# Second-layer cross-attention repacked for array tiles: block-masked K, zero-padded V kept in two resident tiles, per-quadrant value matmuls, and zero-padded expert-bias operands

A Trainium2 kernel in Tile, reviewed for correctness before it was run.

## The reference

~~~python
import numpy as np
import jax
import jax.numpy as jnp
def _softmax(x, axis=-1):
    return jax.nn.softmax(x, axis=axis)
def _gelu(x):
    return jax.nn.gelu(x, approximate=True)
def _silu(x):
    return jax.nn.silu(x)
def _sigmoid(x):
    return jax.nn.sigmoid(x)
def _layernorm(x, axis=-1, eps=1e-05):
    m = jnp.mean(x, axis=axis, keepdims=True)
    v = jnp.var(x, axis=axis, keepdims=True)
    return (x - m) / jnp.sqrt(v + eps)
def _scatter_add(tgt, idx, src, axis=0):
    return tgt.at[idx].add(src)
def _segment_sum(src, seg, n):
    return jax.ops.segment_sum(src, seg, n)
kernel_name = 'mk_flamingo_gated_d2_seqx_r4_137342'
def setup_inputs(seed: int=0):
    np.random.seed(seed)
    _w = jnp.asarray
    def _rec_inputs():
        import jax
        import jax.numpy as jnp
        _rk = jax.random.key(seed)
        x = 7.22e-05 + 1 * jax.random.normal(jax.random.fold_in(_rk, 1), (64, 256, 256), jnp.float32)
        _lenS = 256 - jax.random.randint(jax.random.fold_in(_rk, 7), (64,), 0, max(1, 256 // 4) + 1, jnp.int32)
        _lenS2 = 120 - jax.random.randint(jax.random.fold_in(_rk, 8), (64,), 0, max(1, 120 // 4) + 1, jnp.int32)
        _ctx_1024P = jax.random.normal(jax.random.fold_in(_rk, 11), (64, 16, 256), jnp.float32)
        _ctx_1024c = jax.random.dirichlet(jax.random.fold_in(_rk, 511), 0.3 * jnp.ones((16,), jnp.float32), (64, 120))
        _ctx_1024t = jnp.einsum('bsk,bkd->bsd', _ctx_1024c, _ctx_1024P)
        _ctx_1024t = _ctx_1024t * jax.lax.rsqrt(jnp.mean(jnp.square(_ctx_1024t)) + 1e-12) * 0.953939
        ctx_1024 = 4.13588e-05 + 0.999923 * (_ctx_1024t + 0.3 * jax.random.normal(jax.random.fold_in(_rk, 611), (64, 120, 256), jnp.float32))
        _g = jax.random.normal(jax.random.fold_in(_rk, 9001), (2, 2), jnp.float32)
        _g = jnp.sign(_g) * jnp.maximum(jnp.abs(_g), 1.0) + (_g == 0) * 1.0
        g_xattn = _g[0]
        g_ffn = _g[1]
        return (x, ctx_1024, g_xattn, g_ffn)
    x, ctx_1024, g_xattn, g_ffn = _rec_inputs()
    def _L0_xattn_setup():
        import jax, jax.numpy as jnp
        import numpy as np
        B, NQ, NK = (4, 512, 512)
        QDIM = CDIM = 256
        H, DH = (16, 64)
        SCALE = DH ** (-0.5)
        WSTD = 0.02
        key = jax.random.key(seed)
        ks = jax.random.split(key, 6)
        inner = H * DH
        return {'x': jax.random.normal(ks[0], (B, NQ, QDIM), dtype=jnp.float32), 'context': jax.random.normal(ks[1], (B, NK, CDIM), dtype=jnp.float32), 'Wq': jax.random.normal(ks[2], (inner, QDIM), dtype=jnp.float32) * WSTD, 'Wk': jax.random.normal(ks[3], (inner, CDIM), dtype=jnp.float32) * WSTD, 'Wv': jax.random.normal(ks[4], (inner, CDIM), dtype=jnp.float32) * WSTD, 'Wo': jax.random.normal(ks[5], (QDIM, inner), dtype=jnp.float32) * WSTD, 'bo': jnp.zeros((QDIM,), dtype=jnp.float32)}
    _L0_xattn_all = _L0_xattn_setup()
    _L0_xattn_in = {k: v for k, v in _L0_xattn_all.items() if k in ('Wq', 'Wk', 'Wv', 'Wo', 'bo')}
    del _L0_xattn_all
    def _L0_ffn_setup():
        import jax, jax.numpy as jnp
        import numpy as np
        THRESHOLD = 0.1
        key = jax.random.key(seed)
        k1, k2, k3 = jax.random.split(key, 3)
        B, S, D, E = (4, 1024, 256, 8)
        inputs = jax.random.normal(k1, (B, S, D), dtype=jnp.float32)
        gate_w = jax.random.normal(k2, (D, E), dtype=jnp.float32) * 0.02
        gate_b = jnp.zeros((E,), dtype=jnp.float32)
        expert_w = jax.random.normal(k3, (E, D, D), dtype=jnp.float32) * 0.02
        expert_b = jnp.zeros((E, D), dtype=jnp.float32)
        return {'inputs': inputs, 'gate_w': gate_w, 'gate_b': gate_b, 'expert_w': expert_w, 'expert_b': expert_b}
    _L0_ffn_all = _L0_ffn_setup()
    _L0_ffn_in = {k: v for k, v in _L0_ffn_all.items() if k in ('gate_w', 'gate_b', 'expert_w', 'expert_b')}
    del _L0_ffn_all
    def _L1_xattn_setup():
        import jax, jax.numpy as jnp
        import numpy as np
        B, S, D, H = (4, 512, 256, 16)
        DK = D // H
        key = jax.random.key(seed)
        ks = jax.random.split(key, 8)
        scale = 1.0 / np.sqrt(D)
        return {'q': jax.random.normal(ks[0], (B, S, D), jnp.float32), 'k': jax.random.normal(ks[1], (B, S, D), jnp.float32), 'v': jax.random.normal(ks[2], (B, S, D), jnp.float32), 'wq': jax.random.normal(ks[3], (D, D), jnp.float32) * scale, 'bq': jnp.zeros((D,), jnp.float32), 'wk': jax.random.normal(ks[4], (D, D), jnp.float32) * scale, 'bk': jnp.zeros((D,), jnp.float32), 'wv': jax.random.normal(ks[5], (D, D), jnp.float32) * scale, 'bv': jnp.zeros((D,), jnp.float32), 'wo': jax.random.normal(ks[6], (D, D), jnp.float32) * scale, 'bo': jnp.zeros((D,), jnp.float32)}
    _L1_xattn_all = _L1_xattn_setup()
    _L1_xattn_in = {k: v for k, v in _L1_xattn_all.items() if k in ('wq', 'bq', 'wk', 'bk', 'wv', 'bv', 'wo', 'bo')}
    del _L1_xattn_all
    def _L1_ffn_setup():
        import jax, jax.numpy as jnp
        import numpy as np
        NUM_EXPERTS = 8
        HIDDEN = 256
        INTER = 256
        BATCH = 2
        SEQ = 256
        TOP_K = 2
        SWIGLU_ALPHA = 1.702
        LIMIT = 7.0
        def _grouped_mm(x, w, expert_ids):
            onehot = jax.nn.one_hot(expert_ids, w.shape[0], dtype=x.dtype)
            y_all = jnp.einsum('tk,ekn->etn', x, w)
            return jnp.einsum('te,etn->tn', onehot, y_all)
        def _gpt_oss_swiglu(x):
            gate = jnp.minimum(x[..., ::2], LIMIT)
            up = jnp.clip(x[..., 1::2], -LIMIT, LIMIT)
            glu = gate * jax.nn.sigmoid(gate * SWIGLU_ALPHA)
            return (up + 1.0) * glu
        key = jax.random.key(seed)
        ks = jax.random.split(key, 7)
        hidden_states = jax.random.normal(ks[0], (BATCH, SEQ, HIDDEN), jnp.float32)
        router_indices = jax.random.randint(ks[1], (BATCH * SEQ, TOP_K), 0, NUM_EXPERTS)
        routing_weights = jax.nn.softmax(jax.random.normal(ks[2], (BATCH * SEQ, NUM_EXPERTS), jnp.float32), axis=-1)
        scale = 0.02
        gate_up_proj = jax.random.normal(ks[3], (NUM_EXPERTS, HIDDEN, 2 * INTER), jnp.float32) * scale
        gate_up_proj_bias = jax.random.normal(ks[4], (NUM_EXPERTS, 2 * INTER), jnp.float32) * scale
        down_proj = jax.random.normal(ks[5], (NUM_EXPERTS, INTER, HIDDEN), jnp.float32) * scale
        down_proj_bias = jax.random.normal(ks[6], (NUM_EXPERTS, HIDDEN), jnp.float32) * scale
        return {'hidden_states': hidden_states, 'router_indices': router_indices, 'routing_weights': routing_weights, 'gate_up_proj': gate_up_proj, 'gate_up_proj_bias': gate_up_proj_bias, 'down_proj': down_proj, 'down_proj_bias': down_proj_bias}
    _L1_ffn_all = _L1_ffn_setup()
    _L1_ffn_in = {k: v for k, v in _L1_ffn_all.items() if k in ('router_indices', 'routing_weights', 'gate_up_proj', 'gate_up_proj_bias', 'down_proj', 'down_proj_bias')}
    del _L1_ffn_all
    return {'x': x, 'ctx_1024': ctx_1024, 'g_xattn': g_xattn, 'g_ffn': g_ffn, 'L0_xattn_Wq': _L0_xattn_in['Wq'], 'L0_xattn_Wk': _L0_xattn_in['Wk'], 'L0_xattn_Wv': _L0_xattn_in['Wv'], 'L0_xattn_Wo': _L0_xattn_in['Wo'], 'L0_xattn_bo': _L0_xattn_in['bo'], 'L0_ffn_gate_w': _L0_ffn_in['gate_w'], 'L0_ffn_gate_b': _L0_ffn_in['gate_b'], 'L0_ffn_expert_w': _L0_ffn_in['expert_w'], 'L0_ffn_expert_b': _L0_ffn_in['expert_b'], 'L1_xattn_wq': _L1_xattn_in['wq'], 'L1_xattn_bq': _L1_xattn_in['bq'], 'L1_xattn_wk': _L1_xattn_in['wk'], 'L1_xattn_bk': _L1_xattn_in['bk'], 'L1_xattn_wv': _L1_xattn_in['wv'], 'L1_xattn_bv': _L1_xattn_in['bv'], 'L1_xattn_wo': _L1_xattn_in['wo'], 'L1_xattn_bo': _L1_xattn_in['bo'], 'L1_ffn_router_indices': _L1_ffn_in['router_indices'], 'L1_ffn_routing_weights': _L1_ffn_in['routing_weights'], 'L1_ffn_gate_up_proj': _L1_ffn_in['gate_up_proj'], 'L1_ffn_gate_up_proj_bias': _L1_ffn_in['gate_up_proj_bias'], 'L1_ffn_down_proj': _L1_ffn_in['down_proj'], 'L1_ffn_down_proj_bias': _L1_ffn_in['down_proj_bias']}
def reference(x, ctx_1024, g_xattn, g_ffn, L0_xattn_Wq, L0_xattn_Wk, L0_xattn_Wv, L0_xattn_Wo, L0_xattn_bo, L0_ffn_gate_w, L0_ffn_gate_b, L0_ffn_expert_w, L0_ffn_expert_b, L1_xattn_wq, L1_xattn_bq, L1_xattn_wk, L1_xattn_bk, L1_xattn_wv, L1_xattn_bv, L1_xattn_wo, L1_xattn_bo, L1_ffn_router_indices, L1_ffn_routing_weights, L1_ffn_gate_up_proj, L1_ffn_gate_up_proj_bias, L1_ffn_down_proj, L1_ffn_down_proj_bias):
    import jax
    import jax.numpy as jnp
    def _L0_xattn_ref(x, context, Wq, Wk, Wv, Wo, bo):
        import jax, jax.numpy as jnp
        import numpy as np
        B, NQ, NK = (4, 512, 512)
        QDIM = CDIM = 256
        H, DH = (16, 64)
        SCALE = DH ** (-0.5)
        WSTD = 0.02
        b, nq, _ = x.shape
        nk = context.shape[1]
        q = (x @ Wq.T).reshape(b, nq, H, DH)
        k = (context @ Wk.T).reshape(b, nk, H, DH)
        v = (context @ Wv.T).reshape(b, nk, H, DH)
        sim = jnp.einsum('bihd,bjhd->bhij', q, k) * SCALE
        attn = jax.nn.softmax(sim, axis=-1)
        out = jnp.einsum('bhij,bjhd->bihd', attn, v).reshape(b, nq, H * DH)
        return out @ Wo.T + bo
    def _L0_ffn_ref(inputs, gate_w, gate_b, expert_w, expert_b):
        import jax, jax.numpy as jnp
        import numpy as np
        THRESHOLD = 0.1
        d = inputs.shape[-1]
        x = inputs.reshape(-1, d)
        gate_logits = jax.nn.softmax(x @ gate_w + gate_b, axis=-1)
        selected = (gate_logits >= THRESHOLD).astype(x.dtype)
        weights = gate_logits * selected
        wsum = jnp.sum(weights, axis=-1, keepdims=True)
        weights = weights / jnp.where(wsum == 0, jnp.ones_like(wsum), wsum)
        E = expert_w.shape[0]
        out = jnp.zeros((x.shape[0], expert_w.shape[-1]), dtype=x.dtype)
        for e in range(E):
            out = out + weights[:, e:e + 1] * (x @ expert_w[e] + expert_b[e])
        return out.reshape(*inputs.shape[:-1], out.shape[-1])
    def _L1_xattn_ref(q, k, v, wq, bq, wk, bk, wv, bv, wo, bo):
        import jax, jax.numpy as jnp
        import numpy as np
        B, S, D, H = (4, 512, 256, 16)
        DK = D // H
        b, s, _ = q.shape
        def proj(x, w, bias):
            y = x @ w + bias
            return y.reshape(b, -1, H, DK).transpose(0, 2, 1, 3)
        qh, kh, vh = (proj(q, wq, bq), proj(k, wk, bk), proj(v, wv, bv))
        scores = jnp.einsum('bhqd,bhkd->bhqk', qh, kh) / np.sqrt(DK).astype(jnp.float32)
        attn = jax.nn.softmax(scores, axis=-1)
        out = jnp.einsum('bhqk,bhkd->bhqd', attn, vh)
        out = out.transpose(0, 2, 1, 3).reshape(b, s, D)
        return out @ wo + bo
    def _L1_ffn_ref(hidden_states, router_indices, routing_weights, gate_up_proj, gate_up_proj_bias, down_proj, down_proj_bias):
        import jax, jax.numpy as jnp
        import numpy as np
        NUM_EXPERTS = 8
        HIDDEN = 256
        INTER = 256
        BATCH = 2
        SEQ = 256
        TOP_K = 2
        SWIGLU_ALPHA = 1.702
        LIMIT = 7.0
        def _grouped_mm(x, w, expert_ids):
            onehot = jax.nn.one_hot(expert_ids, w.shape[0], dtype=x.dtype)
            y_all = jnp.einsum('tk,ekn->etn', x, w)
            return jnp.einsum('te,etn->tn', onehot, y_all)
        def _gpt_oss_swiglu(x):
            gate = jnp.minimum(x[..., ::2], LIMIT)
            up = jnp.clip(x[..., 1::2], -LIMIT, LIMIT)
            glu = gate * jax.nn.sigmoid(gate * SWIGLU_ALPHA)
            return (up + 1.0) * glu
        B = hidden_states.shape[0]
        H = hidden_states.shape[-1]
        x = hidden_states.reshape(-1, H)
        M = x.shape[0]
        top_k = router_indices.shape[1]
        num_experts = gate_up_proj.shape[0]
        topk_weights = jnp.take_along_axis(routing_weights, router_indices, axis=1)
        flat_experts = router_indices.reshape(-1)
        sort_idx = jnp.argsort(flat_experts)
        sorted_pos = sort_idx // top_k
        expert_sorted = flat_experts[sort_idx]
        grouped = x[sorted_pos]
        gate_up = _grouped_mm(grouped, gate_up_proj, expert_sorted)
        gate_up = gate_up + gate_up_proj_bias[expert_sorted]
        inter = _gpt_oss_swiglu(gate_up)
        down = _grouped_mm(inter, down_proj, expert_sorted)
        down = down + down_proj_bias[expert_sorted]
        down = down * topk_weights.reshape(-1)[sort_idx][:, None]
        out = jnp.zeros((M, H), x.dtype).at[sorted_pos].add(down)
        return out.reshape(B, -1, H)
    x = x + jnp.tanh(g_xattn[0]) * _L0_xattn_ref(_layernorm(x, axis=-1), ctx_1024, L0_xattn_Wq, L0_xattn_Wk, L0_xattn_Wv, L0_xattn_Wo, L0_xattn_bo)
    x = x + jnp.tanh(g_ffn[0]) * _L0_ffn_ref(_layernorm(x, axis=-1), L0_ffn_gate_w, L0_ffn_gate_b, L0_ffn_expert_w, L0_ffn_expert_b)
    x = x + jnp.tanh(g_xattn[1]) * _L1_xattn_ref(_layernorm(x, axis=-1), ctx_1024, ctx_1024, L1_xattn_wq, L1_xattn_bq, L1_xattn_wk, L1_xattn_bk, L1_xattn_wv, L1_xattn_bv, L1_xattn_wo, L1_xattn_bo)
    x = x + jnp.tanh(g_ffn[1]) * _L1_ffn_ref(_layernorm(x, axis=-1), L1_ffn_router_indices, L1_ffn_routing_weights, L1_ffn_gate_up_proj, L1_ffn_gate_up_proj_bias, L1_ffn_down_proj, L1_ffn_down_proj_bias)
    return x
_drawn_inputs = setup_inputs
def setup_inputs(seed=0):
    import zlib
    import numpy as np
    out = dict(_drawn_inputs(seed))
    spreads = {'g_ffn': (-1.0, 0.6),
     'L0_xattn_bo': (0.0, 0.1),
     'L0_ffn_gate_b': (0.0, 0.272),
     'L0_ffn_expert_b': (0.0, 0.1),
     'L1_xattn_bq': (0.0, 0.417),
     'L1_xattn_bk': (0.0, 2.0),
     'L1_xattn_bv': (0.0, 0.1),
     'L1_xattn_bo': (0.0, 0.1)}
    factors = {'L0_xattn_Wq': 8.0,
     'L0_xattn_Wk': 8.0,
     'L1_ffn_routing_weights': 8.0,
     'L1_ffn_gate_up_proj': 8.0,
     'L1_ffn_gate_up_proj_bias': 8.0,
     'L1_ffn_down_proj': 8.0,
     'L1_ffn_down_proj_bias': 36.08}
    for name, (base, spread) in spreads.items():
        noise = np.random.default_rng([zlib.crc32(name.encode()), seed]).standard_normal(out[name].shape)
        drawn = base * np.exp(spread * noise) if base else spread * noise
        out[name] = jnp.asarray(drawn.astype(out[name].dtype))
    for name, factor in factors.items():
        out[name] = (out[name] * factor).astype(out[name].dtype)
    return out
~~~

## The kernel before

This version passed the check below.

~~~python
from contextlib import ExitStack
import concourse.bass as bass
import concourse.tile as tile
from concourse import mybir
from concourse.masks import make_identity
from concourse._compat import with_exitstack
F32 = mybir.dt.float32
I32 = mybir.dt.int32
AF = mybir.ActivationFunctionType
ALU = mybir.AluOpType
AX = mybir.AxisListType
P = 128
D = 256
NQ = 256
NK = 120
NB = 2
NT = NB * NQ // P
TOK = NB * NQ
CTX = NB * NK
H0, D0 = 16, 64
H1, D1 = 16, 16
NC0 = H0 * D0 // P
NE = 8
VSTEP = P + D1
EPS = 1e-5
THRESHOLD = 0.1
ALPHA = 1.702
LIMIT = 7.0
@with_exitstack
def kernel_body(
    ctx: ExitStack,
    tc: tile.TileContext,
    x,
    ctxT,
    g,
    wqT0,
    wkT0,
    wvT0,
    woT0,
    bo0,
    gate_w,
    gate_b,
    expert_w,
    expert_b,
    wq1,
    bq1,
    wk1,
    bk1,
    wv1,
    bv1,
    wo1,
    bo1,
    ridx,
    rw,
    gu_w,
    gu_b,
    dn_w,
    dn_b,
    out,
    n_groups,
):
    nc = tc.nc
    PSUM = bass.MemoryType.PSUM
    const = ctx.enter_context(tc.tile_pool(name="const", bufs=1))
    wp = ctx.enter_context(tc.tile_pool(name="weights", bufs=1))
    xp = ctx.enter_context(tc.tile_pool(name="x", bufs=3))
    cp = ctx.enter_context(tc.tile_pool(name="ctx", bufs=3))
    lnp = ctx.enter_context(tc.tile_pool(name="ln", bufs=2))
    xnp = ctx.enter_context(tc.tile_pool(name="xn", bufs=1))
    tok2 = ctx.enter_context(tc.tile_pool(name="tok2", bufs=2))
    t4 = ctx.enter_context(tc.tile_pool(name="t4", bufs=4))
    kp = ctx.enter_context(tc.tile_pool(name="k", bufs=2))
    vp = ctx.enter_context(tc.tile_pool(name="v", bufs=2))
    exp_p = ctx.enter_context(tc.tile_pool(name="exp", bufs=4))
    atp = ctx.enter_context(tc.tile_pool(name="attnT", bufs=5))
    aop = ctx.enter_context(tc.tile_pool(name="ao", bufs=1))
    bdp = ctx.enter_context(tc.tile_pool(name="bd", bufs=2))
    sm = ctx.enter_context(tc.tile_pool(name="small", bufs=4))
    ps_s = ctx.enter_context(tc.tile_pool(name="ps_s", bufs=2, space=PSUM))
    ps_t = ctx.enter_context(tc.tile_pool(name="ps_t", bufs=2, space=PSUM))
    ps_m = ctx.enter_context(tc.tile_pool(name="ps_m", bufs=2, space=PSUM))
    def mm_psum():
        return ps_m.tile([P, 512], F32, tag="mm", name="mm")
    def t_psum():
        return ps_t.tile([P, 512], F32, tag="tp", name="tp")
    xv = x.rearrange("(b p c) d -> p b (c d)", p=P, c=NQ // P)
    ov = out.rearrange("(b p c) d -> p b (c d)", p=P, c=NQ // P)
    ctxv = ctxT.rearrange("(k p) n -> p k n", p=P)
    def load_group(gi):
        xt = xp.tile([P, NT, D], F32, tag="x", name="xt")
        nc.sync.dma_start(
            out=xt.rearrange("p (b c) d -> p b (c d)", b=NB),
            in_=xv[:, gi * NB : (gi + 1) * NB, :],
        )
        ct = cp.tile([P, 2, CTX], F32, tag="ct", name="ct")
        nc.sync.dma_start(out=ct, in_=ctxv[:, :, gi * CTX : (gi + 1) * CTX])
        return xt, ct
    first = load_group(0)
    def weight(ap, name, k):
        n = ap.shape[-1]
        t = wp.tile([P, k, n], F32, tag=name, name=name)
        nc.sync.dma_start(out=t, in_=ap.rearrange("(k p) n -> p k n", p=P))
        return t
    def rows(ap, name):
        n = ap.shape[-1]
        t = const.tile([P, n], F32, tag=name, name=name)
        nc.sync.dma_start(out=t, in_=ap.partition_broadcast(P))
        return t
    def plain(ap, name, dtype=F32):
        t = const.tile(list(ap.shape), dtype, tag=name, name=name)
        nc.sync.dma_start(out=t, in_=ap)
        return t
    ident = const.tile([P, P], F32, tag="ident", name="ident")
    make_identity(nc, ident)
    mhalf = const.tile([P, NT], F32, tag="mhalf", name="mhalf")
    nc.gpsimd.memset(mhalf, -0.5)
    wk0_s = weight(wkT0, "wk0", 2)
    wv0_s = weight(wvT0, "wv0", 2)
    wq0_s = weight(wqT0, "wq0", 2)
    g_s = rows(g, "g")
    bo0_s = rows(bo0, "bo0")
    wo0_s = weight(woT0, "wo0", NC0)
    gw_s = weight(gate_w, "gw", 2)
    gb_s = rows(gate_b, "gb")
    ew_s = wp.tile([P, 2, NE, D], F32, tag="ew", name="ew")
    for k in range(2):
        nc.sync.dma_start(
            out=ew_s[:, k], in_=expert_w[:, k * P : (k + 1) * P, :].rearrange("e p n -> p e n")
        )
    eb_s = plain(expert_b, "eb")
    wq1_s = weight(wq1, "wq1", 2)
    wk1_s = weight(wk1, "wk1", 2)
    wv1_s = weight(wv1, "wv1", 2)
    wo1_s = weight(wo1, "wo1", 2)
    bq1_s = plain(bq1, "bq1")
    bk1_s = plain(bk1, "bk1")
    bv1_s = rows(bv1, "bv1")
    bo1_s = rows(bo1, "bo1")
    tg = const.tile([P, 4], F32, tag="tg", name="tg")
    nc.scalar.activation(tg, g_s, AF.Tanh)
    tg_x0, tg_x1, tg_f0, tg_f1 = (tg[:, i : i + 1] for i in range(4))
    nc.vector.tensor_scalar(bo0_s, bo0_s, tg_x0, None, ALU.mult)
    nc.vector.tensor_scalar(bo1_s, bo1_s, tg_x1, None, ALU.mult)
    hmask = const.tile([P, 8], F32, tag="hmask", name="hmask")
    nc.gpsimd.memset(hmask, 1.0)
    nc.gpsimd.affine_select(
        out=hmask, in_=hmask, compare_op=ALU.is_ge, fill=0.0,
        base=0, pattern=[[-D1, 8]], channel_multiplier=1,
    )
    nc.gpsimd.affine_select(
        out=hmask, in_=hmask, compare_op=ALU.is_ge, fill=0.0,
        base=D1 - 1, pattern=[[D1, 8]], channel_multiplier=-1,
    )
    vsp = []
    for i in range(2):
        t = const.tile([NK, 8 * VSTEP], F32, tag=f"vsp{i}", name=f"vsp{i}")
        nc.gpsimd.memset(t, 0.0)
        vsp.append(t)
    def layernorm_T(xt):
        st = lnp.tile([P, NT, 6], F32, tag="st", name="st")
        mv = lnp.tile([P, NT, 2], F32, tag="mv", name="mv")
        for t in range(NT):
            nc.vector.bn_stats(out=st[:, t, :], in_=xt[:, t, :])
            nc.vector.bn_aggr(out=mv[:, t, :], in_=st[:, t, :])
        rstd = lnp.tile([P, NT], F32, tag="rstd", name="rstd")
        nc.gpsimd.tensor_scalar(rstd, mv[:, :, 1], EPS, None, ALU.add)
        nc.gpsimd.tensor_tensor(rstd, rstd, mhalf, ALU.pow)
        xn = xnp.tile([P, NT, D], F32, tag="xn", name="xn")
        for t in range(NT):
            nc.vector.tensor_scalar(
                xn[:, t, :], xt[:, t, :], mv[:, t, 0:1], rstd[:, t : t + 1],
                ALU.subtract, ALU.mult,
            )
        xnT = t4.tile([P, 2, TOK], F32, tag="t4", name="xnT")
        for k in range(2):
            tp = t_psum()
            for t in range(NT):
                nc.tensor.transpose(
                    tp[:, t * P : (t + 1) * P], xn[:, t, k * P : (k + 1) * P], ident
                )
            nc.scalar.copy(xnT[:, k, :], tp)
        return xnT
    def softmax(sp, scale):
        sv = sp[:, :, : 4 * NK].rearrange("p j (c n) -> p j c n", n=NK)
        mx = sm.tile([P, 2, 4], F32, tag="mx", name="mx")
        nc.vector.tensor_reduce(mx, sv, AX.X, ALU.max)
        ex = exp_p.tile([P, 2, 4, NK], F32, tag="ex", name="ex")
        nc.vector.tensor_tensor(
            ex, sv, mx.unsqueeze(3).to_broadcast([P, 2, 4, NK]), ALU.subtract
        )
        nc.scalar.activation(ex, ex, AF.Exp, scale=scale)
        s = sm.tile([P, 2, 4], F32, tag="sum", name="sum")
        nc.vector.tensor_reduce(s, ex, AX.X, ALU.add)
        nc.vector.reciprocal(s, s)
        nc.gpsimd.tensor_tensor(
            ex, ex, s.unsqueeze(3).to_broadcast([P, 2, 4, NK]), ALU.mult
        )
        return ex
    def transposed(exs, c):
        tp = t_psum()
        for j in range(2):
            for t in range(2):
                o = (j * 2 + t) * P
                nc.tensor.transpose(tp[:NK, o : o + P], exs[t][:, j, c, :], ident)
        aT = atp.tile([NK, 2, NQ], F32, tag="aT", name="aT")
        nc.scalar.copy(aT.rearrange("p j n -> p (j n)"), tp[:NK, :])
        return aT
    def project_out(xt, aoT, w, n, gate, gated_bias):
        nc.gpsimd.tensor_tensor(
            xt, xt, gated_bias.unsqueeze(1).to_broadcast([P, NT, D]), ALU.add
        )
        for tt in range(NT // 2):
            ps = mm_psum()
            for i in range(2):
                t = tt * 2 + i
                for c in range(n):
                    nc.tensor.matmul(
                        ps[:, i * D : (i + 1) * D],
                        lhsT=aoT[:, c, t * P : (t + 1) * P],
                        rhs=w[:, c, :],
                        start=(c == 0),
                        stop=(c == n - 1),
                    )
            xs = xt[:, tt * 2 : tt * 2 + 2, :].rearrange("p t d -> p (t d)")
            nc.vector.scalar_tensor_tensor(xs, ps, gate, xs, ALU.mult, ALU.add)
    def context0(ct):
        kT = kp.tile([P, NC0, CTX], F32, tag="kT", name="kT")
        for c2 in range(NC0 // 2):
            ps = mm_psum()
            for i in range(2):
                c = c2 * 2 + i
                for k in range(2):
                    nc.tensor.matmul(
                        ps[:, i * CTX : (i + 1) * CTX],
                        lhsT=wk0_s[:, k, c * P : (c + 1) * P],
                        rhs=ct[:, k, :],
                        start=(k == 0),
                        stop=(k == 1),
                    )
            nc.scalar.copy(
                kT[:, c2 * 2 : c2 * 2 + 2, :].rearrange("p c n -> p (c n)"), ps[:, : 2 * CTX]
            )
        vs = []
        for b in range(NB):
            v = vp.tile([NK, H0 * D0], F32, tag="v0", name="v0")
            for n in range(2):
                ps = mm_psum()
                for k in range(2):
                    nc.tensor.matmul(
                        ps[:NK, :],
                        lhsT=ct[:, k, b * NK : (b + 1) * NK],
                        rhs=wv0_s[:, k, n * 512 : (n + 1) * 512],
                        start=(k == 0),
                        stop=(k == 1),
                    )
                nc.scalar.copy(v[:, n * 512 : (n + 1) * 512], ps[:NK, :])
            vs.append(v)
        return kT, vs
    def attention0(xt, xnT, kT, vs):
        aoT = aop.tile([P, NC0, TOK], F32, tag="ao0", name="ao0")
        nch = NC0 // 2
        def queries(hf):
            qT = tok2.tile([P, nch, TOK], F32, tag="qT", name="qT")
            for ci in range(nch):
                c = hf * nch + ci
                ps = mm_psum()
                for k in range(2):
                    nc.tensor.matmul(
                        ps,
                        lhsT=wq0_s[:, k, c * P : (c + 1) * P],
                        rhs=xnT[:, k, :],
                        start=(k == 0),
                        stop=(k == 1),
                    )
                nc.scalar.copy(qT[:, ci, :], ps)
            return qT
        def scores(hf, b, qT):
            exs = []
            for t in range(2):
                o = b * NQ + t * P
                sp = ps_s.tile([P, 2, 512], F32, tag="sp", name="sp")
                for ci in range(nch):
                    for j in range(2):
                        r = slice(j * D0, (j + 1) * D0)
                        nc.tensor.matmul(
                            sp[:, j, ci * NK : (ci + 1) * NK],
                            lhsT=qT[r, ci, o : o + P],
                            rhs=kT[r, hf * nch + ci, b * NK : (b + 1) * NK],
                            start=True,
                            stop=True,
                        )
                exs.append(softmax(sp, D0**-0.5))
            return exs
        def attend(hf, b, exs):
            for c2 in range(nch // 2):
                aTs = [transposed(exs, c2 * 2 + i) for i in range(2)]
                ps = mm_psum()
                for i in range(2):
                    for j in range(2):
                        h = 2 * (hf * nch + c2 * 2 + i) + j
                        nc.tensor.matmul(
                            ps[j * D0 : (j + 1) * D0, i * NQ : (i + 1) * NQ],
                            lhsT=vs[b][:, h * D0 : (h + 1) * D0],
                            rhs=aTs[i][:, j, :],
                            start=True,
                            stop=True,
                        )
                c = hf * nch + c2 * 2
                nc.scalar.copy(
                    aoT[:, c : c + 2, b * NQ : (b + 1) * NQ],
                    ps.rearrange("p (i n) -> p i n", i=2),
                )
        before = None
        for hf in range(2):
            qT = queries(hf)
            for b in range(NB):
                now = (hf, b, scores(hf, b, qT))
                if before is not None:
                    attend(*before)
                before = now
        attend(*before)
        project_out(xt, aoT, wo0_s, NC0, tg_x0, bo0_s)
    def add_weighted_bias(xt, w, bias):
        tp = t_psum()
        for t in range(NT):
            nc.tensor.transpose(tp[:NE, t * P : (t + 1) * P], w[:, t, :], ident)
        wT = sm.tile([NE, TOK], F32, tag="wT", name="wT", bufs=1)
        nc.scalar.copy(wT, tp[:NE, :])
        for tt in range(NT // 2):
            ps = mm_psum()
            for i in range(2):
                t = tt * 2 + i
                nc.tensor.matmul(
                    ps[:, i * D : (i + 1) * D],
                    lhsT=wT[:, t * P : (t + 1) * P],
                    rhs=bias,
                    start=True,
                    stop=True,
                )
            xs = xt[:, tt * 2 : tt * 2 + 2, :].rearrange("p t d -> p (t d)")
            nc.vector.tensor_tensor(xs, ps, xs, ALU.add)
    def ffn0(xt):
        xnT = layernorm_T(xt)
        ps = mm_psum()
        for t in range(NT):
            for k in range(2):
                nc.tensor.matmul(
                    ps[:, t * NE : (t + 1) * NE],
                    lhsT=xnT[:, k, t * P : (t + 1) * P],
                    rhs=gw_s[:, k, :],
                    start=(k == 0),
                    stop=(k == 1),
                )
        full = [P, NT, NE]
        w = sm.tile(full, F32, tag="w", name="w")
        s = sm.tile([P, NT], F32, tag="ws", name="ws")
        z = sm.tile([P, NT], F32, tag="wz", name="wz")
        wide = s.unsqueeze(2).to_broadcast(full)
        nc.vector.tensor_tensor(
            w, ps[:, : NT * NE].rearrange("p (t e) -> p t e", t=NT),
            gb_s.unsqueeze(1).to_broadcast(full), ALU.add,
        )
        nc.vector.tensor_reduce(s, w, AX.X, ALU.max)
        nc.vector.tensor_tensor(w, w, wide, ALU.subtract)
        nc.scalar.activation(w, w, AF.Exp)
        nc.vector.tensor_reduce(s, w, AX.X, ALU.add)
        nc.vector.reciprocal(s, s)
        nc.vector.tensor_tensor(w, w, wide, ALU.mult)
        nc.vector.scalar_tensor_tensor(w, w, THRESHOLD, w, ALU.is_ge, ALU.mult)
        nc.vector.tensor_reduce(s, w, AX.X, ALU.add)
        nc.vector.tensor_scalar(z, s, 0.0, None, ALU.is_equal)
        nc.vector.tensor_tensor(s, s, z, ALU.add)
        nc.vector.reciprocal(s, s)
        nc.vector.tensor_tensor(w, w, wide, ALU.mult)
        nc.vector.tensor_scalar(w, w, tg_f0, None, ALU.mult)
        add_weighted_bias(xt, w, eb_s)
        for t in range(NT):
            for e2 in range(NE // 2):
                ps = mm_psum()
                for k in range(2):
                    nc.tensor.matmul(
                        ps,
                        lhsT=xnT[:, k, t * P : (t + 1) * P],
                        rhs=ew_s[:, k, e2 * 2 : e2 * 2 + 2, :].rearrange("p e n -> p (e n)"),
                        start=(k == 0),
                        stop=(k == 1),
                    )
                for i in range(2):
                    e = e2 * 2 + i
                    nc.vector.scalar_tensor_tensor(
                        xt[:, t, :], ps[:, i * D : (i + 1) * D], w[:, t, e : e + 1],
                        xt[:, t, :], ALU.mult, ALU.add,
                    )
    def context1(ct):
        ps = mm_psum()
        for m in range(2):
            for k in range(2):
                nc.tensor.matmul(
                    ps[:, m * CTX : (m + 1) * CTX],
                    lhsT=wk1_s[:, k, m * P : (m + 1) * P],
                    rhs=ct[:, k, :],
                    start=(k == 0),
                    stop=(k == 1),
                )
        kT = tok2.tile([P, 2, CTX], F32, tag="kT1", name="kT1")
        for m in range(2):
            nc.scalar.activation(
                kT[:, m, :], ps[:, m * CTX : (m + 1) * CTX], AF.Identity,
                bias=bk1_s[:, m : m + 1],
            )
        ps = mm_psum()
        for b in range(NB):
            for k in range(2):
                nc.tensor.matmul(
                    ps[:NK, b * D : (b + 1) * D],
                    lhsT=ct[:, k, b * NK : (b + 1) * NK],
                    rhs=wv1_s[:, k, :],
                    start=(k == 0),
                    stop=(k == 1),
                )
        v = tok2.tile([NK, NB, D], F32, tag="v1", name="v1", bufs=1)
        nc.vector.tensor_tensor(
            v, ps[:NK, :].rearrange("p (b d) -> p b d", b=NB),
            bv1_s[:NK, :].unsqueeze(1).to_broadcast([NK, NB, D]), ALU.add,
        )
        return kT, v
    def attention1(xt, kT, v):
        xnT = layernorm_T(xt)
        qT = t4.tile([P, 2, TOK], F32, tag="t4", name="qT1")
        for m in range(2):
            ps = mm_psum()
            for k in range(2):
                nc.tensor.matmul(
                    ps,
                    lhsT=wq1_s[:, k, m * P : (m + 1) * P],
                    rhs=xnT[:, k, :],
                    start=(k == 0),
                    stop=(k == 1),
                )
            nc.scalar.activation(qT[:, m, :], ps, AF.Identity, bias=bq1_s[:, m : m + 1])
        aoT = t4.tile([P, 2, TOK], F32, tag="t4", name="ao1")
        def scores(b, m):
            kbd = bdp.tile([P, 8, NK], F32, tag="kbd", name="kbd")
            nc.gpsimd.tensor_tensor(
                kbd,
                kT[:, m, b * NK : (b + 1) * NK].unsqueeze(1).to_broadcast([P, 8, NK]),
                hmask.unsqueeze(2).to_broadcast([P, 8, NK]),
                ALU.mult,
            )
            nc.gpsimd.tensor_copy(
                vsp[m].rearrange("p (h s) -> p h s", s=VSTEP)[:, :, :D1],
                v[:, b, m * P : (m + 1) * P].rearrange("p (h d) -> p h d", d=D1),
            )
            exs = []
            for t in range(2):
                o = b * NQ + t * P
                sp = ps_s.tile([P, 2, 512], F32, tag="sp", name="sp")
                for j in range(2):
                    nc.tensor.matmul(
                        sp[:, j, : 4 * NK],
                        lhsT=qT[:, m, o : o + P],
                        rhs=kbd[:, j * 4 : (j + 1) * 4, :].rearrange("p h n -> p (h n)"),
                        start=True,
                        stop=True,
                    )
                exs.append(softmax(sp, D1**-0.5))
            return exs
        def attend(b, m, exs):
            aTs = [transposed(exs, c) for c in range(4)]
            ps = mm_psum()
            for c in range(4):
                for j in range(2):
                    h = j * 4 + c
                    nc.tensor.matmul(
                        ps[:, :NQ],
                        lhsT=vsp[m][:, h * P : (h + 1) * P],
                        rhs=aTs[c][:, j, :],
                        start=(c == 0 and j == 0),
                        stop=(c == 3 and j == 1),
                    )
            nc.scalar.copy(aoT[:, m, b * NQ : (b + 1) * NQ], ps[:, :NQ])
        before = None
        for b in range(NB):
            for m in range(2):
                now = (b, m, scores(b, m))
                if before is not None:
                    attend(*before)
                before = now
        attend(*before)
        project_out(xt, aoT, wo1_s, 2, tg_x1, bo1_s)
    def ffn1(xt):
        shape = [P, NT, NE]
        idx = sm.tile([P, NT, 2], I32, tag="idx", name="idx", bufs=1)
        rws = sm.tile(shape, F32, tag="rws", name="rws", bufs=1)
        for b in range(NB):
            tb = slice(b * NQ, (b + 1) * NQ)
            nc.sync.dma_start(
                out=idx[:, b * 2 : b * 2 + 2, :], in_=ridx[tb, :].rearrange("(p c) k -> p c k", p=P)
            )
            nc.sync.dma_start(
                out=rws[:, b * 2 : b * 2 + 2, :], in_=rw[tb, :].rearrange("(p c) e -> p c e", p=P)
            )
        gub_s = plain(gu_b, "gub")
        dnb_s = plain(dn_b, "dnb")
        lane_i = sm.tile([P, NE], I32, tag="lane_i", name="lane_i", bufs=1)
        nc.gpsimd.iota(lane_i, pattern=[[1, NE]], base=0, channel_multiplier=0)
        lane = sm.tile([P, NE], F32, tag="lane", name="lane", bufs=1)
        nc.vector.tensor_copy(lane, lane_i)
        idxf = sm.tile([P, NT, 2], F32, tag="idxf", name="idxf", bufs=1)
        nc.vector.tensor_copy(idxf, idx)
        w = sm.tile(shape, F32, tag="w1", name="w1", bufs=1)
        hit = sm.tile(shape, F32, tag="hit", name="hit", bufs=1)
        for k, o in enumerate((w, hit)):
            nc.vector.tensor_tensor(
                o, lane.unsqueeze(1).to_broadcast(shape),
                idxf[:, :, k : k + 1].to_broadcast(shape), ALU.is_equal,
            )
        nc.vector.tensor_tensor(w, w, hit, ALU.add)
        nc.vector.tensor_tensor(w, w, rws, ALU.mult)
        nc.vector.tensor_scalar(w, w, tg_f1, None, ALU.mult)
        xnT = layernorm_T(xt)
        add_weighted_bias(xt, w, dnb_s)
        for e in range(NE):
            gu = kp.tile([P, 2, 2, D], F32, tag="kT", name="gu")
            nc.sync.dma_start(out=gu, in_=gu_w[e].rearrange("(k p) s n -> p k s n", p=P))
            dn = cp.tile([P, 2, D], F32, tag="ct", name="dn")
            nc.sync.dma_start(out=dn, in_=dn_w[e].rearrange("(k p) n -> p k n", p=P))
            hT = t4.tile([P, 2, TOK], F32, tag="t4", name="hT")
            for m in range(2):
                pss = []
                for s in range(2):
                    ps = mm_psum()
                    for k in range(2):
                        nc.tensor.matmul(
                            ps,
                            lhsT=gu[:, k, s, m * P : (m + 1) * P],
                            rhs=xnT[:, k, :],
                            start=(k == 0),
                            stop=(k == 1),
                        )
                    pss.append(ps)
                gate = atp.tile([P, TOK], F32, tag="aT", name="gate")
                up = atp.tile([P, TOK], F32, tag="aT", name="up")
                sig = atp.tile([P, TOK], F32, tag="aT", name="sig")
                nc.vector.tensor_scalar(
                    gate, pss[0], gub_s[:, e, 0, m : m + 1], LIMIT, ALU.add, ALU.min
                )
                nc.vector.tensor_scalar(
                    up, pss[1], gub_s[:, e, 1, m : m + 1], LIMIT, ALU.add, ALU.min
                )
                nc.vector.tensor_scalar(up, up, -LIMIT, 1.0, ALU.max, ALU.add)
                nc.scalar.activation(sig, gate, AF.Sigmoid, scale=ALPHA)
                nc.vector.tensor_tensor(gate, gate, sig, ALU.mult)
                nc.vector.tensor_tensor(hT[:, m, :], up, gate, ALU.mult)
            for tt in range(NT // 2):
                ps = mm_psum()
                for i in range(2):
                    t = tt * 2 + i
                    for m in range(2):
                        nc.tensor.matmul(
                            ps[:, i * D : (i + 1) * D],
                            lhsT=hT[:, m, t * P : (t + 1) * P],
                            rhs=dn[:, m, :],
                            start=(m == 0),
                            stop=(m == 1),
                        )
                for i in range(2):
                    t = tt * 2 + i
                    nc.vector.scalar_tensor_tensor(
                        xt[:, t, :], ps[:, i * D : (i + 1) * D], w[:, t, e : e + 1],
                        xt[:, t, :], ALU.mult, ALU.add,
                    )
    xt, ct = first
    xnT, kv0 = layernorm_T(xt), context0(ct)
    for gi in range(n_groups):
        last = gi + 1 == n_groups
        if not last:
            xt_next, ct_next = load_group(gi + 1)
        attention0(xt, xnT, *kv0)
        kv1 = context1(ct)
        ffn0(xt)
        if not last:
            xnT, kv0 = layernorm_T(xt_next), context0(ct_next)
        attention1(xt, *kv1)
        if gi == 0:
            ffn1(xt)
        nc.sync.dma_start(
            out=ov[:, gi * NB : (gi + 1) * NB, :],
            in_=xt.rearrange("p (b c) d -> p b (c d)", b=NB),
        )
        if not last:
            xt, ct = xt_next, ct_next
def _laid_out(i):
    import numpy as np
    c = np.ascontiguousarray
    a = {k: np.asarray(v) for k, v in i.items()}
    def columns(v):
        return c(v.reshape(-1, P).T)
    gu = a["L1_ffn_gate_up_proj"]
    gub = a["L1_ffn_gate_up_proj_bias"]
    return {
        "x": c(a["x"].reshape(-1, D)),
        "ctxT": c(a["ctx_1024"].reshape(-1, D).T),
        "g": np.concatenate([a["g_xattn"], a["g_ffn"]]),
        "wqT0": c(a["L0_xattn_Wq"].T),
        "wkT0": c(a["L0_xattn_Wk"].T),
        "wvT0": c(a["L0_xattn_Wv"].T),
        "woT0": c(a["L0_xattn_Wo"].T),
        "bo0": c(a["L0_xattn_bo"]),
        "gate_w": c(a["L0_ffn_gate_w"]),
        "gate_b": c(a["L0_ffn_gate_b"]),
        "expert_w": c(a["L0_ffn_expert_w"]),
        "expert_b": c(a["L0_ffn_expert_b"]),
        "wq1": c(a["L1_xattn_wq"]),
        "bq1": columns(a["L1_xattn_bq"]),
        "wk1": c(a["L1_xattn_wk"]),
        "bk1": columns(a["L1_xattn_bk"]),
        "wv1": c(a["L1_xattn_wv"]),
        "bv1": c(a["L1_xattn_bv"]),
        "wo1": c(a["L1_xattn_wo"]),
        "bo1": c(a["L1_xattn_bo"]),
        "ridx": c(a["L1_ffn_router_indices"]),
        "rw": c(a["L1_ffn_routing_weights"]),
        "gu_w": c(gu.reshape(NE, D, D, 2).transpose(0, 1, 3, 2)),
        "gu_b": c(gub.reshape(NE, 2, P, 2).transpose(2, 0, 3, 1)),
        "dn_w": c(a["L1_ffn_down_proj"]),
        "dn_b": c(a["L1_ffn_down_proj_bias"]),
    }
def _program(arrays, n_tokens, n_groups):
    import concourse.bacc as bacc
    nc = bacc.Bacc("TRN2", target_bir_lowering=False, num_devices=1)
    args = [
        nc.dram_tensor(f"in_{k}", v.shape, mybir.dt.from_np(v.dtype), kind="ExternalInput").ap()
        for k, v in arrays.items()
    ]
    args.append(nc.dram_tensor("out_x", (n_tokens, D), F32, kind="ExternalOutput").ap())
    with tile.TileContext(nc) as tc:
        kernel_body(tc, *args, n_groups=n_groups)
    return nc
def kernel(**inputs):
    from concourse.bass_utils import run_bass_kernel_spmd
    arrays = _laid_out(inputs)
    n = arrays["x"].shape[0]
    nc = _program(arrays, n, n // TOK)
    r = run_bass_kernel_spmd(nc, [{f"in_{k}": v for k, v in arrays.items()}], core_ids=[0])
    return r.results[0]["out_x"].reshape(n // NQ, NQ, D)
~~~

## The change

The change cuts tensor and GpSimd work in the second attention layer. Scores contract only the 64 partitions that hold four heads, so the masked K tile shrinks from eight copies to four. The value product writes one 32-partition strip per head pair, from a V tile whose zero padding is set once and whose live columns are written straight out of PSUM, alternating between two tiles by group. The expert-bias matmul uses full 128-row operands whose unused rows are zero.

~~~diff
--- before.py
+++ after.py
@@ -20,9 +20,9 @@
 H0, D0 = 16, 64
 H1, D1 = 16, 16
 NC0 = H0 * D0 // P
 NE = 8
-VSTEP = P + D1
+VW = 2 * D1
 EPS = 1e-5
 THRESHOLD = 0.1
 ALPHA = 1.702
 LIMIT = 7.0
@@ -126,9 +126,16 @@
     for k in range(2):
         nc.sync.dma_start(
             out=ew_s[:, k], in_=expert_w[:, k * P : (k + 1) * P, :].rearrange("e p n -> p e n")
         )
-    eb_s = plain(expert_b, "eb")
+    def padded(ap, name):
+        t = const.tile([P, ap.shape[-1]], F32, tag=name, name=name)
+        nc.gpsimd.memset(t, 0.0)
+        nc.sync.dma_start(out=t[: ap.shape[0], :], in_=ap)
+        return t
+    eb_s = padded(expert_b, "eb")
+    wT = const.tile([P, TOK], F32, tag="wT", name="wT")
+    nc.gpsimd.memset(wT, 0.0)
     wq1_s = weight(wq1, "wq1", 2)
     wk1_s = weight(wk1, "wk1", 2)
     wv1_s = weight(wv1, "wv1", 2)
     wo1_s = weight(wo1, "wo1", 2)
@@ -140,21 +147,23 @@
     nc.scalar.activation(tg, g_s, AF.Tanh)
     tg_x0, tg_x1, tg_f0, tg_f1 = (tg[:, i : i + 1] for i in range(4))
     nc.vector.tensor_scalar(bo0_s, bo0_s, tg_x0, None, ALU.mult)
     nc.vector.tensor_scalar(bo1_s, bo1_s, tg_x1, None, ALU.mult)
-    hmask = const.tile([P, 8], F32, tag="hmask", name="hmask")
-    nc.gpsimd.memset(hmask, 1.0)
+    hmask8 = const.tile([P, 8], F32, tag="hmask8", name="hmask8")
+    nc.gpsimd.memset(hmask8, 1.0)
     nc.gpsimd.affine_select(
-        out=hmask, in_=hmask, compare_op=ALU.is_ge, fill=0.0,
+        out=hmask8, in_=hmask8, compare_op=ALU.is_ge, fill=0.0,
         base=0, pattern=[[-D1, 8]], channel_multiplier=1,
     )
     nc.gpsimd.affine_select(
-        out=hmask, in_=hmask, compare_op=ALU.is_ge, fill=0.0,
+        out=hmask8, in_=hmask8, compare_op=ALU.is_ge, fill=0.0,
         base=D1 - 1, pattern=[[D1, 8]], channel_multiplier=-1,
     )
+    hmask = const.tile([P, 4], F32, tag="hmask", name="hmask")
+    nc.gpsimd.tensor_tensor(hmask, hmask8[:, :4], hmask8[:, 4:], ALU.add)
     vsp = []
     for i in range(2):
-        t = const.tile([NK, 8 * VSTEP], F32, tag=f"vsp{i}", name=f"vsp{i}")
+        t = const.tile([NK, NB, H1 // 2, 2 * VW], F32, tag=f"vsp{i}", name=f"vsp{i}")
         nc.gpsimd.memset(t, 0.0)
         vsp.append(t)
     def layernorm_T(xt):
         st = lnp.tile([P, NT, 6], F32, tag="st", name="st")
@@ -323,10 +332,9 @@
     def add_weighted_bias(xt, w, bias):
         tp = t_psum()
         for t in range(NT):
             nc.tensor.transpose(tp[:NE, t * P : (t + 1) * P], w[:, t, :], ident)
-        wT = sm.tile([NE, TOK], F32, tag="wT", name="wT", bufs=1)
-        nc.scalar.copy(wT, tp[:NE, :])
+        nc.scalar.copy(wT[:NE, :], tp[:NE, :])
         for tt in range(NT // 2):
             ps = mm_psum()
             for i in range(2):
                 t = tt * 2 + i
@@ -390,9 +398,9 @@
                     nc.vector.scalar_tensor_tensor(
                         xt[:, t, :], ps[:, i * D : (i + 1) * D], w[:, t, e : e + 1],
                         xt[:, t, :], ALU.mult, ALU.add,
                     )
-    def context1(ct):
+    def context1(ct, v):
         ps = mm_psum()
         for m in range(2):
             for k in range(2):
                 nc.tensor.matmul(
@@ -417,13 +425,16 @@
                     rhs=wv1_s[:, k, :],
                     start=(k == 0),
                     stop=(k == 1),
                 )
-        v = tok2.tile([NK, NB, D], F32, tag="v1", name="v1", bufs=1)
-        nc.vector.tensor_tensor(
-            v, ps[:NK, :].rearrange("p (b d) -> p b d", b=NB),
-            bv1_s[:NK, :].unsqueeze(1).to_broadcast([NK, NB, D]), ALU.add,
-        )
+        pv = ps[:NK, :].rearrange("p (b r i d) -> p b r i d", b=NB, i=2, d=D1)
+        bv = bv1_s[:NK, :].rearrange("p (r i d) -> p r i d", i=2, d=D1)
+        for i in range(2):
+            for b in range(NB):
+                o = i * (VW + D1)
+                nc.vector.tensor_tensor(
+                    v[:, b, :, o : o + D1], pv[:, b, :, i, :], bv[:, :, i, :], ALU.add
+                )
         return kT, v
     def attention1(xt, kT, v):
         xnT = layernorm_T(xt)
         qT = t4.tile([P, 2, TOK], F32, tag="t4", name="qT1")
@@ -439,45 +450,42 @@
                 )
             nc.scalar.activation(qT[:, m, :], ps, AF.Identity, bias=bq1_s[:, m : m + 1])
         aoT = t4.tile([P, 2, TOK], F32, tag="t4", name="ao1")
         def scores(b, m):
-            kbd = bdp.tile([P, 8, NK], F32, tag="kbd", name="kbd")
+            kbd = bdp.tile([P, 4, NK], F32, tag="kbd", name="kbd")
             nc.gpsimd.tensor_tensor(
                 kbd,
-                kT[:, m, b * NK : (b + 1) * NK].unsqueeze(1).to_broadcast([P, 8, NK]),
-                hmask.unsqueeze(2).to_broadcast([P, 8, NK]),
+                kT[:, m, b * NK : (b + 1) * NK].unsqueeze(1).to_broadcast([P, 4, NK]),
+                hmask.unsqueeze(2).to_broadcast([P, 4, NK]),
                 ALU.mult,
-            )
-            nc.gpsimd.tensor_copy(
-                vsp[m].rearrange("p (h s) -> p h s", s=VSTEP)[:, :, :D1],
-                v[:, b, m * P : (m + 1) * P].rearrange("p (h d) -> p h d", d=D1),
             )
             exs = []
             for t in range(2):
                 o = b * NQ + t * P
                 sp = ps_s.tile([P, 2, 512], F32, tag="sp", name="sp")
                 for j in range(2):
+                    r = slice(j * 64, (j + 1) * 64)
                     nc.tensor.matmul(
                         sp[:, j, : 4 * NK],
-                        lhsT=qT[:, m, o : o + P],
-                        rhs=kbd[:, j * 4 : (j + 1) * 4, :].rearrange("p h n -> p (h n)"),
+                        lhsT=qT[r, m, o : o + P],
+                        rhs=kbd[r].rearrange("p h n -> p (h n)"),
                         start=True,
                         stop=True,
                     )
                 exs.append(softmax(sp, D1**-0.5))
             return exs
         def attend(b, m, exs):
             aTs = [transposed(exs, c) for c in range(4)]
             ps = mm_psum()
-            for c in range(4):
+            for c in (0, 2, 1, 3):
                 for j in range(2):
-                    h = j * 4 + c
+                    r, i = j * 2 + c // 2, c % 2
                     nc.tensor.matmul(
-                        ps[:, :NQ],
-                        lhsT=vsp[m][:, h * P : (h + 1) * P],
+                        ps[r * VW : (r + 1) * VW, :NQ],
+                        lhsT=v[:, b, m * 4 + r, i * VW : (i + 1) * VW],
                         rhs=aTs[c][:, j, :],
-                        start=(c == 0 and j == 0),
-                        stop=(c == 3 and j == 1),
+                        start=(i == 0),
+                        stop=(i == 1),
                     )
             nc.scalar.copy(aoT[:, m, b * NQ : (b + 1) * NQ], ps[:, :NQ])
         before = None
         for b in range(NB):
@@ -500,9 +508,9 @@
             nc.sync.dma_start(
                 out=rws[:, b * 2 : b * 2 + 2, :], in_=rw[tb, :].rearrange("(p c) e -> p c e", p=P)
             )
         gub_s = plain(gu_b, "gub")
-        dnb_s = plain(dn_b, "dnb")
+        dnb_s = padded(dn_b, "dnb")
         lane_i = sm.tile([P, NE], I32, tag="lane_i", name="lane_i", bufs=1)
         nc.gpsimd.iota(lane_i, pattern=[[1, NE]], base=0, channel_multiplier=0)
         lane = sm.tile([P, NE], F32, tag="lane", name="lane", bufs=1)
         nc.vector.tensor_copy(lane, lane_i)
@@ -576,9 +584,9 @@
         last = gi + 1 == n_groups
         if not last:
             xt_next, ct_next = load_group(gi + 1)
         attention0(xt, xnT, *kv0)
-        kv1 = context1(ct)
+        kv1 = context1(ct, vsp[gi % 2])
         ffn0(xt)
         if not last:
             xnT, kv0 = layernorm_T(xt_next), context0(ct_next)
         attention1(xt, *kv1)
~~~

## The check

The check is the build for the chip, then a run in the instruction-level simulator with its race detector on. The run must end, and the outputs must be finite and agree with the reference within bounds. The ways it can end:

A. it passes
B. a data race: two accesses to the same memory (SBUF, PSUM or DRAM) that nothing orders, a PSUM bank conflict among them
C. a semaphore race: a wait that different increments can meet, or an increment or clear that is not ordered with a wait and can change what the wait sees
D. deadlock or hang: instructions wait on each other for ever, whether the build finds the cycle, the simulator stops, or the run times out
E. NaN or inf turns up in an output or on the way
F. wrong values: finite, but they differ from the reference by more than the check allows
G. a read of memory that was never written or still holds another tile's data, or an access out of bounds
H. the build refuses the kernel: no space, an operand or instruction that the hardware rules do not allow, or a check of the builder such as low-precision accumulation
I. the chip stops the program with an error

## The review, before the run

**Column strips and accumulation in `attend` (least trust).** The matmuls write `ps[r * VW : (r + 1) * VW, :NQ]`, so outputs start at partitions 0, 32, 64 and 96, with K=120 and M=32. The previous version used output starts of only 0 and 64. The Trainium skill's TensorE page lists 0/32/64/96 as legal column tiles and reports a measured 4×4 packing, so 96 should be accepted. No passing line of this kernel proves that the builder infers a tile there.

The order `(0, 2, 1, 3)` with `r, i = j * 2 + c // 2, c % 2` issues starts on r=0,2,1,3 and then stops on r=0,2,1,3. Four groups are therefore open in one bank. The skill's PSUM page says a starting matmul clears written-bits for its bank over only the 32-partition quadrants it writes, so groups in different quadrants are independent. Each strip fills exactly one quadrant, so no start erases another group. A whole-bank model in the simulator or a group check would break this. All four strips are complete before `nc.scalar.copy(aoT..., ps[:, :NQ])`, and all 128 rows are written.

**Head mapping.** `aTs[c][:, j]` holds head 4j+c of block m. With r=2j+c//2 and i=c%2, 2r+i equals 4j+c. The weights `v[:, b, m * 4 + r, i * VW : (i + 1) * VW]` use pair m·4+r, which is the same global head. Output row r·32+i·16+d is head·16+d, the old layout.

**V packing.** `pv` splits 512 into b=2, r=8, i=2, d=16. The offset `o = i * (VW + D1)` is 0 or 48. The first 32 columns are [v_even, 0] and the next 32 are [0, v_odd], so the two accumulating matmuls fill separate halves of a strip. All three operands of the add are [120, 8, 16]. Only columns 0–15 and 48–63 are ever written, so the zeros set by `nc.gpsimd.memset(t, 0.0)` survive all 32 groups.

**V reuse.** `context1(ct, vsp[gi % 2])` overwrites a tile last read by group gi−2's `attend`. These are tracked tiles, so the write waits on those reads. The reads come earlier in program order, so no cycle forms. Group gi−1 uses the other tile.

**Scores.** `hmask8[:, :4] + hmask8[:, 4:]` is 1 where (p//16)%4 equals c. On rows `r = slice(j * 64, (j + 1) * 64)` this selects head 4j+c. The output is 480 columns in bank j. Row tile j always writes bank j, so two row tiles never share a bank. `attention0` already uses 64-row operands at partition 64. Operand shapes are [64,128] and [64,480].

**Padded bias.** `padded` clears 128 rows and then loads 8; the overlapping memset and DMA are ordered as write after write. `wT` is cleared once, and later only `wT[:NE, :]` is written. Rows 8–127 are zero in both operands, so there is no unwritten read and no NaN. The next rewrite of `wT` waits for the matmuls that read it, as its single slot did before. Nothing inside `add_weighted_bias` assigns the name, so the closure resolves.

**Space.** PSUM stays at 4+2+2=8 banks. Per partition, SBUF loses 3840 bytes of `kbd`, 2048 of `v1` and 1024 of `vsp`. The 2048 bytes of `wT` only move pools. No new rotating tag appears, and `aT` still needs four of five slots at once.

**Semaphores.** There are no manual waits; all are generated. Both `ps` tiles in `context1` are fully consumed before rotation. The four adds read PSUM on one engine, after the matmuls.

**Numerics.** Only exact zero products are added or dropped. The softmax path is unchanged.

The remaining doubts are builder or simulator treatment of output partition 96 and of interleaved groups in one bank. The skill pages support both.

A 0.66, B 0.03, C 0.01, D 0.03, E 0.02, F 0.06, G 0.03, H 0.15, I 0.01

Forecast: A

## The result

The version passed the check. It also gave the right result on a Trainium2 chip.

## Which parts matter

Each of these was run through the same check:

- the change without its part at lines 459 to 479 (from `nc.tensor.matmul(`) of the kernel before: was refused by the build ("IndexError: slice (Some(4), Some(8), None) for dimension 1 is out of range [0, 4] for [128, 4, 120] /   line 645, in _program: kernel_body(tc, *args, n_groups=n_groups) /   line 591, in kernel_body: attention1(xt, *kv1)")

## Why

The version passed the check and gave the right result on a Trainium2 chip. The run with a part left out settles one coupling; the other reasons below are read from the code.

**Four accumulation groups in one bank.** In `attend`, `for c in (0, 2, 1, 3)` with `r, i = j * 2 + c // 2, c % 2` issues starting matmuls to strips 0, 2, 1, 3 and then closing ones to the same strips. Four groups are open in one bank.

Each writes `ps[r * VW : (r + 1) * VW, :NQ]` with `VW = 2 * D1`, or 32 partitions. The Trainium skill's page on PSUM says a starting matmul clears written-bits only in the quadrants that it writes, so these groups do not disturb one another. In every strip i=0 precedes i=1, as `start=(i == 0)` and `stop=(i == 1)` need. With odd c first, the later start would overwrite the odd head's product (not run). Whether plain c order would do as well was not run.

**Head placement.** The offset `o = i * (VW + D1)` is 0 or 48. The two 32-column weight blocks of a pair are therefore [v_even, 0] and [0, v_odd], and 2r+i equals 4j+c, the head whose probabilities `aTs[c][:, j, :]` holds. An offset of `i * VW` would put the odd head in the even head's rows: a finite, wrong sum (not run).

**Zeros and reuse of V.** Both `vsp` tiles are cleared once, and only columns 0–15 and 48–63 are written afterwards. In code order, group gi−2's `attend` reads the tile before `context1(ct, vsp[gi % 2])` of group gi writes it, so the tracked write waits for those reads. The add is `nc.vector.tensor_tensor` with one PSUM input; GpSimd could not have read `ps`.

**Scores.** The four-column `hmask` marks head c and head c+4 of a block. The row slices `qT[r, m, o : o + P]` and `kbd[r]` keep the two apart. With a 128-row contraction on this mask, both heads would be summed into one score (not run). Row tile j writes only `sp[:, j, : 4 * NK]`, a bank of its own, so the two row tiles do not share a bank.

The run without the part at lines 459 to 479 keeps the old `kbd[:, j * 4 : (j + 1) * 4, :]` on the smaller tile, and the old value matmuls in `attend`, which it never reached. The build refused it: "slice (Some(4), Some(8), None) for dimension 1 is out of range [0, 4] for [128, 4, 120]". The smaller `kbd` therefore does not build with the old slicing. That run stopped on a shape, so it says nothing about strips or banks.

**Padded bias operands.** The bias matmul now contracts 128 rows. `padded` clears its tile before the load, and `nc.gpsimd.memset(wT, 0.0)` clears `wT` before `nc.scalar.copy(wT[:NE, :], tp[:NE, :])`. Without the clear of `wT`, rows 8 to 127 would be unwritten, and the 128-row matmul would make an unwritten read (not run).

**Not settled.** No run isolates the V layout, the alternation by `gi % 2` or the padding. Nothing shown measures whether the change is faster.

## On a chip

A simulator pass alone would leave open whether the silicon keeps the four open groups in one bank apart by quadrant and accepts the strip at partition 96. The chip run reported above gave the right result, so for this kernel both points are answered; no repeated runs or other inputs are shown.

## The review in hindsight

The forecast was right. The deciding step was the one on the place given least trust: "Each strip fills exactly one quadrant, so no start erases another group." It came from listing the issue order as r=0,2,1,3 twice and setting the 32-partition strip against the size of the cleared region.

The head mapping was closed with arithmetic ("2r+i equals 4j+c"), and so was the packing ("is 0 or 48"). Those two would have been the likely sources of finite wrong values.

The doubt it kept, on builder or simulator treatment of partition 96 and of interleaved groups, with 0.15 on a build refusal, was stated as a doubt, and the run answered it: the check accepted both. The review checked the new operand shapes, "[64,128] and [64,480]", which is the place where the partial version failed to build. No real flaw shows in its steps.

## What to carry to other kernels

When several accumulation groups are open in one PSUM bank, list the starts and stops in issue order and check that each group has its 32-partition quadrants to itself, and that its starting matmul comes first. When a tile is shrunk, check every slice of it in the same edit; here the old slice on the smaller tile did not build. When an operand is widened with padding, find the line that clears the unused rows, and check that later writes touch only the live part.
